# A change to a kernel

A Trainium2 kernel in raw Bass. Each change is traced through the code before it is run; then its result is given, and at the end why.

## The inputs

From the reference program:

~~~python
kernel_name = 'mk_conv_preact_d2_conv_nchw192_r2_73b36b'
_drawn_inputs = setup_inputs
def setup_inputs(seed: int=0):
    np.random.seed(seed)
    _w = jnp.asarray
    def _rec_inputs():
        import jax
        import jax.numpy as jnp
        _gk = jax.random.key(seed)
        x = -0.0001836 + 1 * jax.random.normal(jax.random.fold_in(_gk, 1), (4, 96, 128, 128), jnp.float32)
        return x
    x = _rec_inputs()
    def _L0_conv_setup():
        import jax, jax.numpy as jnp
        import numpy as np
        B, C, H, W = (8, 96, 128, 128)
        def _dwconv(x, w, pad):
            return jax.lax.conv_general_dilated(x, w, window_strides=(1, 1), padding=[(pad, pad), (pad, pad)], dimension_numbers=('NCHW', 'OIHW', 'NCHW'), feature_group_count=x.shape[1])
        key = jax.random.key(seed)
        k1, k2, k3, k4, k5 = jax.random.split(key, 5)
        x = jax.random.normal(k1, (B, C, H, W), dtype=jnp.float32)
        w1 = jax.random.normal(k2, (C, 1, 1, 1), dtype=jnp.float32) * 0.1
        w3 = jax.random.normal(k3, (C, 1, 3, 3), dtype=jnp.float32) * 0.1
        w5 = jax.random.normal(k4, (C, 1, 5, 5), dtype=jnp.float32) * 0.1
        alpha = jax.random.normal(k5, (4,), dtype=jnp.float32)
        return {'x': x, 'w1': w1, 'w3': w3, 'w5': w5, 'alpha': alpha}
    _L0_conv_all = _L0_conv_setup()
    _L0_conv_in = {k: v for k, v in _L0_conv_all.items() if k in ('w1', 'w3', 'w5', 'alpha')}
    del _L0_conv_all
    def _L1_conv_setup():
        import jax, jax.numpy as jnp
        import numpy as np
        from jax import lax
        key = jax.random.key(seed)
        k1, k2, k3 = jax.random.split(key, 3)
        B, C, H, W = (16, 96, 64, 64)
        x = jax.random.normal(k1, (B, C, H, W), dtype=jnp.float32)
        fan_in = 9.0
        bound = 1.0 / np.sqrt(fan_in)
        w = jax.random.uniform(k2, (1, 1, 3, 3), jnp.float32, -bound, bound)
        b = jax.random.uniform(k3, (1,), jnp.float32, -bound, bound)
        return {'x': x, 'w': w, 'b': b}
    _L1_conv_all = _L1_conv_setup()
    _L1_conv_in = {k: v for k, v in _L1_conv_all.items() if k in ('w', 'b')}
    del _L1_conv_all
    return {'x': x, 'L0_conv_w1': _L0_conv_in['w1'], 'L0_conv_w3': _L0_conv_in['w3'], 'L0_conv_w5': _L0_conv_in['w5'], 'L0_conv_alpha': _L0_conv_in['alpha'], 'L1_conv_w': _L1_conv_in['w'], 'L1_conv_b': _L1_conv_in['b']}
def setup_inputs(seed=0):
    import zlib
    import numpy as np
    out = dict(_drawn_inputs(seed))
    spreads = {}
    factors = {}
    for name, (base, spread) in spreads.items():
        noise = np.random.default_rng([zlib.crc32(name.encode()), seed]).standard_normal(out[name].shape)
        drawn = base * np.exp(spread * noise) if base else spread * noise
        out[name] = jnp.asarray(drawn.astype(out[name].dtype))
    for name, factor in factors.items():
        out[name] = (out[name] * factor).astype(out[name].dtype)
    return out
~~~

## The kernel

This version passes the check below. Parts that the changes do not touch are left out, as marked.

~~~python
import concourse.bass as bass
from concourse import mybir
from contextlib import ExitStack
def preact_conv_stack(nc: bass.Bass, x: bass.AP, w1: bass.AP, w3: bass.AP, w5: bass.AP, alpha: bass.AP,
                      w_b: bass.AP, b_b: bass.AP, out: bass.AP):
    fp32 = mybir.dt.float32
    fp16 = mybir.dt.float16
    bf16 = mybir.dt.bfloat16
    i32 = mybir.dt.int32
    ALU = mybir.AluOpType
    ACT = mybir.ActivationFunctionType
    AX = mybir.AxisListType
    NB, C, H, W = x.shape
    GROUPS = 32
    CG = C // GROUPS
    NU = GROUPS // 2
    P = H
    R = H // 2
    K5 = 5
    PAD = K5 // 2
    WP = W + 2 * PAD
    NM = 2 * K5
    TOEP = 2 * R - 1
    NK = C + 1
    GN_EPS = 1e-5
    SUB = CG * W
    ROW = NB * CG * WP
    EDGE = ROW - 2 * PAD
    HX, HY, HBIAS = 60, 18, 32
    HROWS = (HX, HBIAS + 3)
    FAR = (2, 1)
    TAPS = (range(K5), range(1, K5 - 1))
    NX = 4
    NQ = NU + 3
    NF = 2
    WIN = 8
    RUN = (R + R // WIN - 1) * NM
    G_SCALE = 256.0
    W_SCALE = 2.0 ** 14
    ONE = 2.0 ** 15
    NCROSS = 3
    X, Y = 0, 1
    LO, HI = slice(0, R), slice(R, P)
    HALVES = (LO, HI)
    ctx = ExitStack()
    with ctx:
        def sb(name, shape, dt=fp32):
            return ctx.enter_context(nc.sbuf_tensor(name, shape, dt))
        def sem(name):
            return ctx.enter_context(nc.semaphore(name))
        diag_dram = nc.dram_tensor("diag_scratch", [NK, WIN, RUN], fp16, kind="Internal").ap()
        edge_dram = [nc.dram_tensor(f"edge_scratch{s}", [2, 2, 2, 2, FAR[s], ROW], fp16, kind="Internal").ap() for s in (X, Y)]
        tap_dram = [nc.dram_tensor(f"tap_scratch{s}", [2, 2, 2, 2 * FAR[s] * len(TAPS[s]), ROW], fp16, kind="Internal").ap()
                    for s in (X, Y)]
        k_w1 = sb("k_w1", [NK, 1])
        k_w3 = sb("k_w3", [NK, 3, 3])
        k_w5 = sb("k_w5", [NK, K5, K5])
        k_alpha = sb("k_alpha", [NK, 4])
        k_b = sb("k_b", [NK, 1])
        kern = sb("kern", [NK, K5, K5])
# ... lines 61 to 75 left out
        ones_mean = sb("ones_mean", [P, R])
# ... lines 77 to 84 left out
        gn = [sb(f"gn{s}", [P, 2, 2, 2, NB, CG, WP], fp16) for s in "XY"]
        gn_hi = [t[:, :, 0, :, :, :, :] for t in gn]
        gn_lo = [t[:, :, 1, :, :, :, :] for t in gn]
        halo = [sb(f"halo{s}", [P, 2, NB, CG, WP], fp16) for s in "XY"]
        cross = sb("cross", [P, NCROSS, NB, W])
        stats = sb("stats", [P, 2, 2, NB, 2, 6])
        mean = sb("mean", [P, 2 * NB])
        dev = sb("dev", [P, 8 * NB])
        var = sb("var", [P, 2 * NB])
        std = sb("std", [P, 2 * NB])
        r0 = sb("r0", [P, 2 * NB])
        newton = sb("newton", [P, 2 * NB])
        g_mul = sb("g_mul", [P, 2, 2 * NB])
        g_add = sb("g_add", [P, 2, 2 * NB])
        ps = ctx.enter_context(nc.psum_tensor("ps", [P, CG, 2, 4 * W], fp32))
        ps_h = ctx.enter_context(nc.psum_tensor("ps_h", [P, 4 * W], fp32))
        ps_s = ctx.enter_context(nc.psum_tensor("ps_s", [P, 4 * W], fp32))
        k_in = sem("k_in")
        k_rest = sem("k_rest")
        diag_zero = sem("diag_zero")
        ident_ready = sem("ident_ready")
        picks_zero = sem("picks_zero")
        halo_w_zero = sem("halo_w_zero")
        halo_ones = sem("halo_ones")
        k_step = sem("k_step")
        picks_ready = sem("picks_ready")
        halo_w_made = sem("halo_w_made")
# ... lines 112 to 118 left out
        x_first_in = [sem(f"x_first_in{b}") for b in range(NB)]
        x_unit_in = [sem(f"x_unit_in{n}") for n in range(1, 4)]
        x_in = [sem(f"x_in{r}") for r in range(NX)]
        band_in = [sem(f"band_in{p}") for p in range(2)]
        stored = [sem(f"stored{r}") for r in range(NX)]
        edges_landed = [sem(f"edges_landed{s}") for s in "XY"]
        edges_spread_out = [sem(f"edges_spread_out{s}") for s in "XY"]
        halo_in = [[sem(f"halo_in{s}{p}") for p in range(2)] for s in "XY"]
        conv_done = [sem("conv1_done"), sem("conv2_done")]
        evac_done = [sem("evac1_done"), sem("evac2_done")]
        cross_out = sem("cross_out")
        cross_added = sem("cross_added")
        stats_done = sem("stats_done")
# ... lines 132 to 134 left out
        std_done = sem("std_done")
        norm_step = sem("norm_step")
        affine_ready = sem("affine_ready")
        hi_done = [sem(f"hi_done{s}") for s in "XY"]
        f_done = [sem(f"f_done{s}") for s in "XY"]
        lo_split_done = [sem(f"lo_split_done{s}") for s in "XY"]
        lo_done = [sem(f"lo_done{s}") for s in "XY"]
        NORM_OPS = 7
        WARM_UP = 11
        LAST = NU - 1
        LAG = 2
        PERIODS = NU + LAG
        block = ctx.enter_context(nc.Block())
        def first_channel(i, g):
            return 4 * CG * (i // 2) + 2 * CG * g + CG * (i % 2)
        def x_of(i):
            return xt[:, (i // 2) % NX, :, i % 2, :, :, :]
        def q_of(s, i):
            if s == Y:
                return i + 3
            return i if i < 3 else i + 1
        def unit_of(s, n):
            i = n - 3 if s == Y else n if n < 3 else n - 1
            return i if 0 <= i < NU and q_of(s, i) == n else None
        def f_slot(s, i, b):
            if split(s, i):
                return (NF * s + b) % (2 * NF)
            return NF * s + (NB * i + b) % NF
        def halo_landed(n):
            return 64 * (n // 2 + 1)
        def split(s, i):
            return (s, i) in ((X, 0), (Y, LAST))
        def edges_out(eng, s, i):
            p = i % 2
            pitch = gn[s][0:1, 0, 0, 0, 0, 0, :].ap[0][0]
            eng.wait_ge(lo_done[s], NB * (i + 1))
            if split(s, i):
                eng.wait_ge(lo_split_done[s], 2)
            eng.wait_ge(hi_done[s], NB * (i + 1))
            for side in range(2):
                if s == X:
                    for g in range(2):
                        row = R * g + (0, R - 2)[side]
                        src = gn[s][row:row + 2, p, :, 1 - side, :, :, :].rearrange("r h b c w -> r h (b c w)")
                        eng.dma_start(edge_dram[s][p, g, :, side, :, :].rearrange("h r e -> r h e"), src).then_inc(edges_landed[s], 16)
                else:
                    row = (0, R - 1)[side]
                    src = gn[s][row:row + 1, p, :, 1 - side, :, :, :]
                    eng.dma_start(edge_dram[s][p, :, :, side, 0, :],
                                  bass.AP(src.tensor, src.offset, [[R * pitch, 2], [2 * ROW, 2], [1, ROW]]))\
                       .then_inc(edges_landed[s], 16)
        def edges_spread(eng, s, i):
            p = i % 2
            taps = TAPS[s]
            eng.wait_ge(edges_landed[s], (64, 32)[s] * (i + 1))
            src = edge_dram[s][p, 0, 0, 0, 0:1, :]
            dst = tap_dram[s][p, 0, 0, 0:1, :]
            rows = 8 * FAR[s]
            eng.dma_start(bass.AP(dst.tensor, dst.offset, [[len(taps) * ROW, rows], [ROW, len(taps)], [1, EDGE]]),
                          bass.AP(src.tensor, src.offset + taps[0], [[ROW, rows], [1, len(taps)], [1, EDGE]]))\
               .then_inc(edges_spread_out[s], 16)
        def edges_in(eng, s, i):
            p = i % 2
            n = 2 * FAR[s] * len(TAPS[s])
            eng.wait_ge(edges_spread_out[s], 16 * (i + 1))
            if i >= 2:
                eng.wait_ge(conv_done[s], 4 * CG * (i - 1))
            for g in range(2):
                eng.dma_start(halo[s][R * g:R * g + 2 * n, p, :, :, :].rearrange("r b c w -> r (b c w)")[:, 0:EDGE],
                              tap_dram[s][p, g, :, :, 0:EDGE].rearrange("h r e -> (h r) e")).then_inc(halo_in[s][p], 16)
                eng.dma_start(halo[s][R * g + 2 * n:R * g + 3 * n, p, :, :, :].rearrange("r b c w -> r (b c w)")[:, 0:EDGE],
                              tap_dram[s][p, g, 0, :, 0:EDGE]).then_inc(halo_in[s][p], 16)
        def load_unit(eng, n, b, done):
            for g in range(2):
                c = first_channel(n, g)
                eng.dma_start(xt[HALVES[g], (n // 2) % NX, b, n % 2, :, :, :].rearrange("p c e w -> p (c e) w"),
                              x[b, c:c + CG, :, :].rearrange("c (e p) w -> p (c e) w", e=2)).then_inc(done, 16)
        def load_pair(eng, m, b):
            for g in range(2):
                c = first_channel(2 * m, g)
                eng.dma_start(xt[HALVES[g], m % NX, b, :, :, :, :].rearrange("p u c e w -> p (u c e) w"),
                              x[b, c:c + 2 * CG, :, :].rearrange("c (e p) w -> p (c e) w", e=2)).then_inc(x_in[m % NX], 16)
        def store_unit(eng, n, b):
            for g in range(2):
                c = first_channel(n, g)
                eng.dma_start(out[b, c:c + CG, :, :].rearrange("c (e p) w -> p (c e) w", e=2),
                              xt[HALVES[g], (n // 2) % NX, b, n % 2, :, :, :].rearrange("p c e w -> p (c e) w"))\
                   .then_inc(stored[(n // 2) % NX], 16)
        def store_pair(eng, m, b):
            for g in range(2):
                c = first_channel(2 * m, g)
                eng.dma_start(out[b, c:c + 2 * CG, :, :].rearrange("c (e p) w -> p (c e) w", e=2),
                              xt[HALVES[g], m % NX, b, :, :, :, :].rearrange("p u c e w -> p (u c e) w"))\
                   .then_inc(stored[m % NX], 16)
        @block.sync
        def _(sp):
# ... lines 231 to 237 left out
            def save_runs(rows, to, done):
                src = diag[rows, R - R // WIN:R, :]
                dst = diag_dram[to:to + 1, :, :]
                n = rows.stop - rows.start
                sp.dma_start(bass.AP(dst.tensor, dst.offset, [[2 * WIN * RUN, n], [RUN, WIN], [1, RUN]]),
                             bass.AP(src.tensor, src.offset, [[src.ap[0][0], n], [-(R // WIN) * NM, WIN], [1, RUN]]))\
                  .then_inc(done, 16)
            def save_pair(m, done):
                for g in range(2):
                    k = first_channel(2 * m, g)
                    save_runs(slice(k, k + 2 * CG), 4 * CG * m + g, done)
            def load_band(i):
                m = i // 2
                sp.wait_ge(k_out if m else k_first_out, 32 * max(m, 1))
                if i >= 2:
                    sp.wait_ge(conv_done[X], 4 * CG * (i - 1))
                for c in range(CG):
                    k = 4 * CG * m + 2 * (CG * (i % 2) + c)
                    win = diag_dram[k:k + 1, :, :]
                    sp.dma_start(band5[:, i % 2, c, :],
                                 bass.AP(win.tensor, win.offset + (R // WIN - 1) * NM,
                                         [[RUN, 2 * WIN], [-NM, R // WIN], [1, R * NM]])).then_inc(band_in[i % 2], 16)
# ... lines 260 to 266 left out
            sp.wait_ge(k_last_out, 16)
            win = diag_dram[C:NK, :, :]
            for rows in HALVES:
                sp.dma_start(band3[rows, :], bass.AP(win.tensor, win.offset + (R // WIN - 1) * NM,
                                                     [[RUN, WIN], [-NM, R // WIN], [1, R * NM]])).then_inc(band3_in, 16)
            load_band(1)
            edges_spread(sp, X, 0)
            save_pair(1, k_out)
            edges_in(sp, X, 0)
            sp.wait_ge(halo_ones, 1)
            for b in range(NB):
                load_unit(sp, 3, b, x_unit_in[2])
            def unit_ready(n):
                sp.wait_ge(evac_done[Y], CG * (n + 1))
                sp.wait_ge(cross_added, NCROSS * (n + 1))
            def in_and_out(j, batches):
                m = (j + 3) // 2 if j % 2 else j // 2 - LAG
                for b in batches:
                    if j % 2 and 2 <= m < NU // 2:
                        if m >= NX:
                            sp.wait_ge(stored[m % NX], 128 * (m // NX))
                        load_pair(sp, m, b)
                    elif j % 2 == 0 and m >= 0:
                        unit_ready(2 * m + 1)
                        store_pair(sp, m, b)
                    elif j == PERIODS - 1:
                        unit_ready(LAST - 1)
                        store_unit(sp, LAST - 1, b)
            for j in range(PERIODS):
                y = j - LAG
                if 1 <= j < NU:
                    edges_in(sp, X, j)
                if 0 <= y < LAST:
                    edges_out(sp, Y, y)
                if 1 <= j < LAST:
                    load_band(j + 1)
                if j % 2 == 0 and 2 <= j < NU - 2:
                    save_pair(j // 2 + 1, k_out)
                if 0 <= y < LAST:
                    edges_spread(sp, Y, y)
                in_and_out(j, (0,))
                if 0 <= y < LAST:
                    edges_in(sp, Y, y)
                in_and_out(j, (1,))
                if j + 1 < NU:
                    edges_out(sp, X, j + 1)
                in_and_out(j, (2,))
                if j + 1 < NU:
                    edges_spread(sp, X, j + 1)
                in_and_out(j, (3,))
            unit_ready(LAST)
            for b in (0, 1):
                store_unit(sp, LAST, b)
            for r in range(NX):
                sp.wait_ge(stored[r], 256 if r < NX - 1 else 384)
        @block.tensor
        def _(pe):
            def tiles(s, c, weights, moving, first, last):
                for half in range(2):
                    for rows in HALVES:
                        to = rows if half == 0 else (HI if rows == LO else LO)
                        mm = nc.tensor.matmul(ps[to, c, half, :], weights(rows, half), moving(rows, half),
                                              start=first, stop=last)
                        if last:
                            mm.then_inc(conv_done[s], 1)
            def conv(s, i, c, only=None, statistics=None, mean_at=1, var_at=7):
# ... lines 333 to 353 left out
                for n, (t, m, src) in enumerate(parts):
# ... lines 355 to 360 left out
                    if c == 0 and src is gn_lo[s] and t == taps[0]:
                        pe.wait_ge(lo_done[s], NB * (i + 1))
                        if split(s, i):
                            pe.wait_ge(lo_split_done[s], 2)
                    def band(rows, half):
                        return band5[rows, p, c, m::NM] if s == X else band3[rows, m::NM]
                    tiles(s, c, band, lambda rows, half: src[rows, p, half, :, c, t:t + W], n == 0, False)
            def edge(s, i, c):
                if c == 0:
                    pe.wait_ge(halo_in[s][i % 2], halo_landed(i))
                def used(rows):
                    return slice(rows.start, rows.start + HROWS[s])
                tiles(s, c, lambda rows, half: halo_w[s][used(rows), CG * i + c, half, :] if s == X else halo_w[s][used(rows), half, :],
                      lambda rows, half: halo[s][used(rows), i % 2, :, c, 0:W], False, True)
            def mean_product(n):
                if n > 0:
                    pe.wait_ge(norm_step, NORM_OPS * (n - 1) + 3)
                pe.wait_ge(stats_done, n + 1)
                for rows in HALVES:
                    nc.tensor.matmul(ps_s[rows, 0:8 * NB], ones_mean[rows, :],
                                     stats[rows, n % 2, :, :, :, :].rearrange("h s b e (d t) -> h (s b e d) t", d=2)[:, :, 1],
                                     start=True, stop=True).then_inc(mean_done, 1)
            def var_product(n):
                pe.wait_ge(dev_done, n + 1)
                for rows in HALVES:
                    nc.tensor.matmul(ps_s[rows, 0:24 * NB], ones_var[rows, :],
                                     stats[rows, n % 2, :, :, :, :].rearrange("h s b e t -> h (s b e t)"),
                                     start=True, stop=True).then_inc(var_done, 1)
            def halo_weights():
                pe.wait_ge(ident_ready, 3)
                pe.wait_ge(picks_ready, 9)
                for g, rows in enumerate(HALVES):
                    def of_half(t):
                        return t[:, 0:C].rearrange("k (m g u) -> k m g u", g=2, u=2 * CG)[:, :, g, :]
                    for q in range(4):
                        nc.tensor.matmul(ps_h[rows, 64 * q:64 * q + NU * CG], pick_x[:, q, :], of_half(ident),
                                         start=True, stop=True)
                    for q in range(3):
                        nc.tensor.matmul(ps_h[rows, 256 + 4 * q:257 + 4 * q], pick_y[:, q, :], ident[:, C:NK],
                                         start=True, stop=True)
                    nc.tensor.matmul(ps_h[rows, 320:320 + NU * CG], k_unscale[:, :], of_half(identb),
                                     start=True, stop=True)
                    nc.tensor.matmul(ps_h[rows, 320 + NU * CG:321 + NU * CG], k_unscale[:, :], identb[:, C:NK],
                                     start=True, stop=True).then_inc(halo_w_made, 1)
            pe.wait_ge(const_ready, 3)
            for _ in range(WARM_UP):
                nc.tensor.matmul(ps[LO, 2, 0, 0:R], ones_mean[LO, :], ones_mean[LO, :], start=True, stop=True)
            mean_product(0)
            var_product(0)
            pe.wait_ge(pads_zero, 8)
            halo_weights()
            for i in range(PERIODS):
                if i == 0:
                    for c in range(CG):
                        conv(X, i, c, "hi")
                    mean_product(1)
                    conv(X, i, 0, "lo")
                    var_product(1)
                    for c in range(1, CG):
                        conv(X, i, c, "lo")
                    pe.wait_ge(halo_w_ready, 9)
                    mean_product(2)
                    for c in range(CG):
# ... lines 424 to 451 left out
        def _(act):
            with nc.allow_non_contiguous_dma(reason="a few small weights"):
                act.dma_start(k_w3[0:C, :, :], w3.rearrange("c a h w -> c (a h) w")).then_inc(k_in, 16)
                act.dma_start(k_alpha[0:C, :], alpha.rearrange("(a n) -> a n", a=1).to_broadcast([C, 4])).then_inc(k_in, 16)
            for b in range(2):
                load_unit(act, 0, b, x_first_in[b])
            act.wait_ge(const_ready, 3)
            nc.scalar.activation(warm[:, :], eps_t[:, :], ACT.Sqrt)
            def root(n):
                act.wait_ge(norm_step, NORM_OPS * n + 3)
                nc.scalar.activation(std[:, :], var[:, :], ACT.Sqrt, bias=eps_t[:, 0:1]).then_inc(std_done, 1)
            def normalize(s, i, batches=range(NB), both=True):
                n = q_of(s, i)
                at = NB * s
                act.wait_ge(affine_ready, n + 1)
                if i == 0:
                    act.wait_ge(pads_zero, 8)
                if i >= 2:
                    act.wait_ge(conv_done[s], 4 * CG * (i - 1))
                for b in batches:
                    k = NB * i + b
                    by = dict(bias=g_add[:, n % 2, at + b:at + b + 1], scale=g_mul[:, n % 2, at + b:at + b + 1])
                    src = x_of(i)[:, b, :, :, :]
                    if both:
                        if k >= NF:
                            act.wait_ge(lo_done[s], k - NF + 1)
                        if i == 1 - s:
                            act.wait_ge(lo_done[X], NB)
                            act.wait_ge(lo_split_done[X], 2)
                        nc.scalar.activation(gn_f[:, f_slot(s, i, b), :, :, :], src, ACT.Identity, **by)
                    nc.scalar.activation(gn_hi[s][:, i % 2, :, b, :, PAD:PAD + W].rearrange("p e c w -> p c e w"), src,
                                         ACT.Identity, **by).then_inc(hi_done[s], 1)
            def cross_over(i, c):
                act.wait_ge(conv_done[Y], 4 * CG * i + 4 * (c + 1))
                if i >= 1:
                    act.wait_ge(cross_added, NCROSS * (i - 1) + c + 1)
                for to, frm in ((LO, HI), (HI, LO)):
                    cr = nc.scalar.activation(cross[to, c, :, :].rearrange("p b w -> p (b w)"), ps[frm, c, 1, :], ACT.Identity,
                                              scale=unscale[frm, NU * CG:NU * CG + 1])
                cr.then_inc(cross_out, 1)
            def halo_weights():
                act.wait_ge(halo_w_made, 2)
                act.wait_ge(halo_w_zero, 1)
                nc.scalar.copy(unscale[:, :], ps_h[:, 320:321 + NU * CG]).then_inc(halo_w_ready, 1)
                made = ps_h[:, 0:256].rearrange("p (q n) -> p n q", q=4)
                for q in range(4):
                    nc.scalar.copy(halo_w[X][:, :, (1, 1, 0, 0)[q], (0, 1, R - 2, R - 1)[q]], made[:, 0:NU * CG, q])\
                      .then_inc(halo_w_ready, 1)
                for q, half, at in ((0, 1, slice(0, 1)), (2, 1, slice(1, R)), (1, 0, slice(R - 1, R)), (2, 0, slice(0, R - 1))):
                    nc.scalar.copy(halo_w[Y][:, half, at], ps_h[:, 256 + 4 * q:257 + 4 * q].to_broadcast([P, at.stop - at.start]))\
                      .then_inc(halo_w_ready, 1)
            root(0)
            normalize(X, 0, both=False)
            halo_weights()
            for b in range(NB):
                load_unit(act, 2, b, x_unit_in[1])
            root(1)
            normalize(X, 1)
            root(2)
            normalize(X, 2)
            root(3)
# ... lines 513 to 525 left out
                    normalize(Y, j - 1, both=j < NU)
                    cross_over(y, 0)
                    cross_over(y, 1)
            for c in range(2, NCROSS):
                cross_over(LAST - 1, c)
            edges_out(act, Y, LAST)
            edges_spread(act, Y, LAST)
            edges_in(act, Y, LAST)
            for c in range(NCROSS):
                cross_over(LAST, c)
            act.wait_ge(evac_done[Y], CG * NU)
            act.wait_ge(cross_added, NCROSS * NU)
            for b in (2, 3):
                store_unit(act, LAST, b)
        @block.vector
        def _(dve):
            for t in (k_w1[C:NK, :], k_w5[C:NK, :, :], k_alpha[C:NK, 0:2], k_alpha[C:NK, 3:4], k_b[0:C, :]):
                nc.vector.memset(t, 0.0).then_inc(k_rest, 1)
            nc.vector.memset(k_alpha[C:NK, 2:3], 1.0).then_inc(k_rest, 1)
            nc.vector.memset(ones_mean[:, :], 1.0 / (4 * R)).then_inc(const_ready, 1)
            nc.vector.memset(ones_var[:, :], 1.0 / (4 * R * SUB // 2)).then_inc(const_ready, 1)
            for s in (X, Y):
                for p in range(2):
                    for at in (0, PAD + W):
                        nc.vector.memset(gn[s][:, p, :, :, :, :, at:at + PAD].rearrange("h k e b c w -> h (k e b c) w"), 0.0)\
                          .then_inc(pads_zero, 1)
            nc.vector.memset(eps_t[:, :], GN_EPS).then_inc(const_ready, 1)
            nc.vector.memset(stats[:, :, :, :, :, :], 0.0).then_inc(const_ready, 1)
            nc.vector.memset(halo_w[X][:, :, :, :], 0.0).then_inc(halo_w_zero, 1)
            nc.vector.memset(pick_x[:, :, :], 0.0).then_inc(picks_zero, 1)
            nc.vector.memset(pick_y[:, :, :], 0.0).then_inc(picks_zero, 1)
            def stats_of(at, i, b):
                if i == 0 and b == 0 and at == X:
                    dve.wait_ge(const_ready, 4)
                flat = x_of(i)[:, b, :, :, :].rearrange("p c e w -> p (c e w)")
                for e in range(2):
                    st = nc.vector.bn_stats(stats[:, q_of(at, i) % 2, at, b, e, :], flat[:, SUB * e:SUB * (e + 1)])
                return st
            def deviations(n):
                halves = stats[:, n % 2, :, :, :, :].rearrange("h s b e (d t) -> h (s b) (e d) t", d=2)[:, :, :, 1]
                dve.wait_ge(mean_done, 2 * (n + 1))
                nc.vector.tensor_reduce(mean[:, :], ps_s[:, 0:8 * NB].rearrange("h (b e) -> h b e", e=4),
                                        AX.X, ALU.add).then_inc(norm_step, 1)
                dve.wait_ge(norm_step, NORM_OPS * n + 1)
                by_sub = dev[:, :].rearrange("h (b e) -> h b e", e=4)
                mean_of = mean[:, :].unsqueeze(2).to_broadcast([P, 2 * NB, 4])
                nc.vector.tensor_tensor(by_sub, halves, mean_of, ALU.subtract).then_inc(norm_step, 1)
                dve.wait_ge(norm_step, NORM_OPS * n + 2)
                nc.vector.scalar_tensor_tensor(out=halves, in0=by_sub, scalar=float(SUB // 2), in1=by_sub,
                                               op0=ALU.mult, op1=ALU.mult).then_inc(dev_done, 1)
            def affine(n):
                dve.wait_ge(var_done, 2 * (n + 1))
                sums = ps_s[:, 0:24 * NB].rearrange("h (b e t) -> h b e t", e=4, t=3)[:, :, :, 1:3]
                nc.vector.tensor_reduce(var[:, :], sums, AX.XY, ALU.add).then_inc(norm_step, 1)
                dve.wait_ge(std_done, n + 1)
                nc.vector.reciprocal(r0[:, :], std[:, :]).then_inc(norm_step, 1)
                dve.wait_ge(norm_step, NORM_OPS * n + 4)
                nc.vector.scalar_tensor_tensor(out=newton[:, :], in0=var[:, :], scalar=GN_EPS, in1=r0[:, :],
                                               op0=ALU.add, op1=ALU.mult).then_inc(norm_step, 1)
                dve.wait_ge(norm_step, NORM_OPS * n + 5)
                nc.vector.scalar_tensor_tensor(out=newton[:, :], in0=newton[:, :], scalar=-0.5 * G_SCALE, in1=r0[:, :],
                                               op0=ALU.mult, op1=ALU.mult).then_inc(norm_step, 1)
                dve.wait_ge(norm_step, NORM_OPS * n + 6)
                for s in (X, Y):
                    last = unit_of(s, n - 2)
                    if last is not None:
                        dve.wait_ge(hi_done[s], NB * (last + 1))
                nc.vector.scalar_tensor_tensor(out=g_mul[:, n % 2, :], in0=newton[:, :], scalar=1.5 * G_SCALE, in1=r0[:, :],
                                               op0=ALU.add, op1=ALU.mult).then_inc(norm_step, 1)
                dve.wait_ge(norm_step, NORM_OPS * n + 7)
                nc.vector.scalar_tensor_tensor(out=g_add[:, n % 2, :], in0=mean[:, :], scalar=-1.0, in1=g_mul[:, n % 2, :],
                                               op0=ALU.mult, op1=ALU.mult).then_inc(affine_ready, 1)
            def evacuate(s, i, c, parts=(0, 1, 2)):
                dve.wait_ge(conv_done[s], 4 * CG * i + 4 * (c + 1))
                at = CG * i + c if s == X else NU * CG
                moved = s == Y and c < NCROSS
                if moved and 0 not in parts:
                    return
                if moved:
                    parts = (0,)
                for n in parts:
                    rows, half = ((slice(0, P), 0), (LO, 1), (HI, 1))[n]
                    frm = rows if half == 0 else (HI if rows == LO else LO)
                    here = x_of(i)[rows, :, c, half, :]
                    ev = nc.vector.scalar_tensor_tensor(
                        out=here, in0=ps[frm, c, half, :].rearrange("h (b w) -> h b w", b=NB),
                        scalar=unscale[rows, at:at + 1], in1=here, op0=ALU.mult, op1=ALU.add)
                if n == 2 or moved:
                    ev.then_inc(evac_done[s], 1)
            def whole_part(s, i):
                n = q_of(s, i)
                at = NB * s
                dve.wait_ge(affine_ready, n + 1)
                if i == LAST:
                    dve.wait_ge(lo_done[X], NB * NU)
                    dve.wait_ge(lo_done[Y], NB * LAST)
                for b in range(NB):
                    nc.vector.tensor_scalar(gn_f[:, f_slot(s, i, b), :, :, :], x_of(i)[:, b, :, :, :],
                                            g_mul[:, n % 2, at + b:at + b + 1], g_add[:, n % 2, at + b:at + b + 1],
                                            ALU.mult, ALU.add).then_inc(f_done[s], 1)
            def low_split(s, i):
                for b in (1, 3):
                    dve.wait_ge(hi_done[s], NB * i + b + 1)
                    dve.wait_ge(f_done[s], b + 1)
                    nc.vector.tensor_tensor(gn_lo[s][:, i % 2, :, b, :, PAD:PAD + W].rearrange("p e c w -> p c e w"),
                                            gn_f[:, f_slot(s, i, b), :, :, :],
                                            gn_hi[s][:, i % 2, :, b, :, PAD:PAD + W].rearrange("p e c w -> p c e w"),
                                            ALU.subtract).then_inc(lo_split_done[s], 1)
            def x_stats(i, b):
                if i == 0:
                    dve.wait_ge(x_first_in[b], 32)
                elif i < 4:
                    if b == 0:
                        dve.wait_ge(x_unit_in[i - 1], 128)
                elif b == 0:
                    m = i // 2
                    dve.wait_ge(x_in[m % NX], 128 * (m // NX + (1 if m % NX >= 2 else 0)))
                return stats_of(X, i, b)
            def x_stats_of_all(i):
                for b in range(NB):
                    st = x_stats(i, b)
                return st
            def y_stats(i):
                dve.wait_ge(evac_done[X], CG * (i + 1))
                for b in range(NB):
                    st = stats_of(Y, i, b)
                st.then_inc(stats_done, 1)
# ... lines 653 to 740 left out
        def _(pool):
# ... lines 742 to 749 left out
            def low_split(s, i):
                pool.wait_ge(pads_zero, 8)
                for b in (0, 2):
                    pool.wait_ge(hi_done[s], NB * i + b + 1)
                    pool.wait_ge(f_done[s], b + 1)
                    nc.gpsimd.tensor_tensor(gn_lo[s][:, i % 2, :, b, :, PAD:PAD + W].rearrange("p e c w -> p c e w"),
                                            gn_f[:, f_slot(s, i, b), :, :, :],
                                            gn_hi[s][:, i % 2, :, b, :, PAD:PAD + W].rearrange("p e c w -> p c e w"),
                                            ALU.subtract).then_inc(lo_done[s], 2)
            def low_part(s, i, batches=range(NB)):
                if i >= 2:
                    pool.wait_ge(conv_done[s], 4 * CG * (i - 1))
                for b in batches:
                    k = NB * i + b
                    pool.wait_ge(hi_done[s], k + 1)
                    nc.gpsimd.tensor_tensor(gn_lo[s][:, i % 2, :, b, :, PAD:PAD + W].rearrange("p e c w -> p c e w"),
                                            gn_f[:, f_slot(s, i, b), :, :, :],
                                            gn_hi[s][:, i % 2, :, b, :, PAD:PAD + W].rearrange("p e c w -> p c e w"),
                                            ALU.subtract).then_inc(lo_done[s], 1)
            def cross_add(i, c):
                pool.wait_ge(cross_out, NCROSS * i + c + 1)
                here = x_of(i)[:, :, c, 1, :]
                nc.gpsimd.tensor_tensor(here, here, cross[:, c, :, :], ALU.add).then_inc(cross_added, 1)
            mid = diag[:, R - 1 - PAD:R + PAD, :][:, ::-1, :]
            pool.wait_ge(picks_zero, 2)
            pool.wait_ge(k_step, 14)
            pick_rows = pick_x[:, :, 0:HX].rearrange("k q (u s j t) -> k q u s j t", u=3, s=2, t=K5)
            for q, side, js, rows in ((0, 1, 2, 0), (1, 1, 1, 0), (2, 0, 1, 4), (3, 0, 2, 3)):
# ... lines 778 to 818 left out
                        low_part(Y, j - 1)
                    else:
                        low_split(Y, LAST)
                    cross_add(y, 0)
                for c in range(1, NCROSS):
                    cross_add(y, c)
            for c in range(NCROSS):
                cross_add(LAST, c)
_INS = ["x", "L0_conv_w1", "L0_conv_w3", "L0_conv_w5", "L0_conv_alpha", "L1_conv_w", "L1_conv_b"]
def kernel(**inputs):
    import numpy as _np
    import concourse.bacc as _bacc
    from concourse import mybir as _mybir
    from concourse.bass_utils import run_bass_kernel_spmd as _run
    nc = _bacc.Bacc("TRN2", target_bir_lowering=False, num_devices=1)
    arrays, args = {}, []
    for name in _INS:
        a = _np.ascontiguousarray(inputs[name])
        arrays[f"in_{name}_dram"] = a
        args.append(nc.dram_tensor(f"in_{name}_dram", a.shape, _mybir.dt.from_np(a.dtype), kind="ExternalInput").ap())
    args.append(nc.dram_tensor("out_0_dram", inputs["x"].shape, _mybir.dt.float32, kind="ExternalOutput").ap())
    preact_conv_stack(nc, *args)
    r = _run(nc, [arrays], core_ids=[0])
    return r.results[0]["out_0_dram"]
~~~

## The check

Each version is built for the chip and then run in the instruction-level simulator with its race detector on. The run must end, and the outputs must be finite and agree with the reference within bounds. A version can fail by a data race, a semaphore race, a deadlock, NaN or inf, wrong values, a read of memory that it has not written, or a refusal by the build. The simulator fills memory that was never written with NaN and refuses most reads of bytes that still belong to an earlier tile.

## Change 1, to the kernel above

~~~diff
--- before.py
+++ after.py
@@ -50,8 +50,6 @@
             return ctx.enter_context(nc.semaphore(name))
         diag_dram = nc.dram_tensor("diag_scratch", [NK, WIN, RUN], fp16, kind="Internal").ap()
         edge_dram = [nc.dram_tensor(f"edge_scratch{s}", [2, 2, 2, 2, FAR[s], ROW], fp16, kind="Internal").ap() for s in (X, Y)]
-        tap_dram = [nc.dram_tensor(f"tap_scratch{s}", [2, 2, 2, 2 * FAR[s] * len(TAPS[s]), ROW], fp16, kind="Internal").ap()
-                    for s in (X, Y)]
         k_w1 = sb("k_w1", [NK, 1])
         k_w3 = sb("k_w3", [NK, 3, 3])
         k_w5 = sb("k_w5", [NK, K5, K5])
@@ -88,16 +86,16 @@
         halo = [sb(f"halo{s}", [P, 2, NB, CG, WP], fp16) for s in "XY"]
         cross = sb("cross", [P, NCROSS, NB, W])
         stats = sb("stats", [P, 2, 2, NB, 2, 6])
-        mean = sb("mean", [P, 2 * NB])
-        dev = sb("dev", [P, 8 * NB])
         var = sb("var", [P, 2 * NB])
         std = sb("std", [P, 2 * NB])
-        r0 = sb("r0", [P, 2 * NB])
         newton = sb("newton", [P, 2 * NB])
         g_mul = sb("g_mul", [P, 2, 2 * NB])
         g_add = sb("g_add", [P, 2, 2 * NB])
         ps = ctx.enter_context(nc.psum_tensor("ps", [P, CG, 2, 4 * W], fp32))
         ps_h = ctx.enter_context(nc.psum_tensor("ps_h", [P, 4 * W], fp32))
+        mean = ps_h[:, 384:384 + 2 * NB]
+        r0 = ps_h[:, 400:400 + 2 * NB]
+        dev = ps_h[:, 416:416 + 8 * NB]
         ps_s = ctx.enter_context(nc.psum_tensor("ps_s", [P, 4 * W], fp32))
         k_in = sem("k_in")
         k_rest = sem("k_rest")
@@ -122,7 +120,6 @@
         band_in = [sem(f"band_in{p}") for p in range(2)]
         stored = [sem(f"stored{r}") for r in range(NX)]
         edges_landed = [sem(f"edges_landed{s}") for s in "XY"]
-        edges_spread_out = [sem(f"edges_spread_out{s}") for s in "XY"]
         halo_in = [[sem(f"halo_in{s}{p}") for p in range(2)] for s in "XY"]
         conv_done = [sem("conv1_done"), sem("conv2_done")]
         evac_done = [sem("evac1_done"), sem("evac2_done")]
@@ -139,7 +136,7 @@
         f_done = [sem(f"f_done{s}") for s in "XY"]
         lo_split_done = [sem(f"lo_split_done{s}") for s in "XY"]
         lo_done = [sem(f"lo_done{s}") for s in "XY"]
-        NORM_OPS = 7
+        NORM_OPS = 8
         WARM_UP = 11
         LAST = NU - 1
         LAG = 2
@@ -160,6 +157,10 @@
             if split(s, i):
                 return (NF * s + b) % (2 * NF)
             return NF * s + (NB * i + b) % NF
+        def crossed(i, c):
+            return c < NCROSS if i < LAST else c >= CG - 2
+        def crossed_to(i):
+            return sum(crossed(n, c) for n in range(i + 1) for c in range(CG))
         def halo_landed(n):
             return 64 * (n // 2 + 1)
         def split(s, i):
@@ -183,27 +184,21 @@
                     eng.dma_start(edge_dram[s][p, :, :, side, 0, :],
                                   bass.AP(src.tensor, src.offset, [[R * pitch, 2], [2 * ROW, 2], [1, ROW]]))\
                        .then_inc(edges_landed[s], 16)
-        def edges_spread(eng, s, i):
+        def edges_in(eng, s, i):
             p = i % 2
             taps = TAPS[s]
+            rows = 2 * FAR[s]
+            n = rows * len(taps)
             eng.wait_ge(edges_landed[s], (64, 32)[s] * (i + 1))
-            src = edge_dram[s][p, 0, 0, 0, 0:1, :]
-            dst = tap_dram[s][p, 0, 0, 0:1, :]
-            rows = 8 * FAR[s]
-            eng.dma_start(bass.AP(dst.tensor, dst.offset, [[len(taps) * ROW, rows], [ROW, len(taps)], [1, EDGE]]),
-                          bass.AP(src.tensor, src.offset + taps[0], [[ROW, rows], [1, len(taps)], [1, EDGE]]))\
-               .then_inc(edges_spread_out[s], 16)
-        def edges_in(eng, s, i):
-            p = i % 2
-            n = 2 * FAR[s] * len(TAPS[s])
-            eng.wait_ge(edges_spread_out[s], 16 * (i + 1))
             if i >= 2:
                 eng.wait_ge(conv_done[s], 4 * CG * (i - 1))
             for g in range(2):
-                eng.dma_start(halo[s][R * g:R * g + 2 * n, p, :, :, :].rearrange("r b c w -> r (b c w)")[:, 0:EDGE],
-                              tap_dram[s][p, g, :, :, 0:EDGE].rearrange("h r e -> (h r) e")).then_inc(halo_in[s][p], 16)
-                eng.dma_start(halo[s][R * g + 2 * n:R * g + 3 * n, p, :, :, :].rearrange("r b c w -> r (b c w)")[:, 0:EDGE],
-                              tap_dram[s][p, g, 0, :, 0:EDGE]).then_inc(halo_in[s][p], 16)
+                src = edge_dram[s][p, g, 0, 0, 0:1, :]
+                for at, parts in ((0, 2), (2, 1)):
+                    eng.dma_start(halo[s][R * g + at * n:R * g + (at + parts) * n, p, :, :, :]
+                                  .rearrange("r b c w -> r (b c w)")[:, 0:EDGE],
+                                  bass.AP(src.tensor, src.offset + taps[0], [[ROW, parts * rows], [1, len(taps)], [1, EDGE]]))\
+                       .then_inc(halo_in[s][p], 16)
         def load_unit(eng, n, b, done):
             for g in range(2):
                 c = first_channel(n, g)
@@ -270,15 +265,14 @@
                 sp.dma_start(band3[rows, :], bass.AP(win.tensor, win.offset + (R // WIN - 1) * NM,
                                                      [[RUN, WIN], [-NM, R // WIN], [1, R * NM]])).then_inc(band3_in, 16)
             load_band(1)
-            edges_spread(sp, X, 0)
+            edges_in(sp, X, 0)
             save_pair(1, k_out)
-            edges_in(sp, X, 0)
             sp.wait_ge(halo_ones, 1)
             for b in range(NB):
                 load_unit(sp, 3, b, x_unit_in[2])
             def unit_ready(n):
                 sp.wait_ge(evac_done[Y], CG * (n + 1))
-                sp.wait_ge(cross_added, NCROSS * (n + 1))
+                sp.wait_ge(cross_added, crossed_to(n))
             def in_and_out(j, batches):
                 m = (j + 3) // 2 if j % 2 else j // 2 - LAG
                 for b in batches:
@@ -294,8 +288,6 @@
                         store_unit(sp, LAST - 1, b)
             for j in range(PERIODS):
                 y = j - LAG
-                if 1 <= j < NU:
-                    edges_in(sp, X, j)
                 if 0 <= y < LAST:
                     edges_out(sp, Y, y)
                 if 1 <= j < LAST:
@@ -303,16 +295,13 @@
                 if j % 2 == 0 and 2 <= j < NU - 2:
                     save_pair(j // 2 + 1, k_out)
                 if 0 <= y < LAST:
-                    edges_spread(sp, Y, y)
-                in_and_out(j, (0,))
-                if 0 <= y < LAST:
                     edges_in(sp, Y, y)
-                in_and_out(j, (1,))
+                in_and_out(j, (0, 1))
                 if j + 1 < NU:
                     edges_out(sp, X, j + 1)
                 in_and_out(j, (2,))
                 if j + 1 < NU:
-                    edges_spread(sp, X, j + 1)
+                    edges_in(sp, X, j + 1)
                 in_and_out(j, (3,))
             unit_ready(LAST)
             for b in (0, 1):
@@ -374,7 +363,7 @@
                       lambda rows, half: halo[s][used(rows), i % 2, :, c, 0:W], False, True)
             def mean_product(n):
                 if n > 0:
-                    pe.wait_ge(norm_step, NORM_OPS * (n - 1) + 3)
+                    pe.wait_ge(norm_step, NORM_OPS * (n - 1) + 4)
                 pe.wait_ge(stats_done, n + 1)
                 for rows in HALVES:
                     nc.tensor.matmul(ps_s[rows, 0:8 * NB], ones_mean[rows, :],
@@ -409,6 +398,8 @@
             var_product(0)
             pe.wait_ge(pads_zero, 8)
             halo_weights()
+            for _ in range(WARM_UP):
+                nc.tensor.matmul(ps[LO, 2, 0, 0:R], ones_mean[LO, :], ones_mean[LO, :], start=True, stop=True)
             for i in range(PERIODS):
                 if i == 0:
                     for c in range(CG):
@@ -458,7 +449,7 @@
             act.wait_ge(const_ready, 3)
             nc.scalar.activation(warm[:, :], eps_t[:, :], ACT.Sqrt)
             def root(n):
-                act.wait_ge(norm_step, NORM_OPS * n + 3)
+                act.wait_ge(norm_step, NORM_OPS * n + 4)
                 nc.scalar.activation(std[:, :], var[:, :], ACT.Sqrt, bias=eps_t[:, 0:1]).then_inc(std_done, 1)
             def normalize(s, i, batches=range(NB), both=True):
                 n = q_of(s, i)
@@ -484,7 +475,7 @@
             def cross_over(i, c):
                 act.wait_ge(conv_done[Y], 4 * CG * i + 4 * (c + 1))
                 if i >= 1:
-                    act.wait_ge(cross_added, NCROSS * (i - 1) + c + 1)
+                    act.wait_ge(cross_added, NCROSS * (i - 1) + min(c, NCROSS - 1) + 1)
                 for to, frm in ((LO, HI), (HI, LO)):
                     cr = nc.scalar.activation(cross[to, c, :, :].rearrange("p b w -> p (b w)"), ps[frm, c, 1, :], ACT.Identity,
                                               scale=unscale[frm, NU * CG:NU * CG + 1])
@@ -503,6 +494,7 @@
             root(0)
             normalize(X, 0, both=False)
             halo_weights()
+            act.wait_ge(x_unit_in[0], 96)
             for b in range(NB):
                 load_unit(act, 2, b, x_unit_in[1])
             root(1)
@@ -529,12 +521,11 @@
             for c in range(2, NCROSS):
                 cross_over(LAST - 1, c)
             edges_out(act, Y, LAST)
-            edges_spread(act, Y, LAST)
             edges_in(act, Y, LAST)
-            for c in range(NCROSS):
+            for c in range(CG - 2, CG):
                 cross_over(LAST, c)
             act.wait_ge(evac_done[Y], CG * NU)
-            act.wait_ge(cross_added, NCROSS * NU)
+            act.wait_ge(cross_added, crossed_to(LAST))
             for b in (2, 3):
                 store_unit(act, LAST, b)
         @block.vector
@@ -564,41 +555,43 @@
             def deviations(n):
                 halves = stats[:, n % 2, :, :, :, :].rearrange("h s b e (d t) -> h (s b) (e d) t", d=2)[:, :, :, 1]
                 dve.wait_ge(mean_done, 2 * (n + 1))
-                nc.vector.tensor_reduce(mean[:, :], ps_s[:, 0:8 * NB].rearrange("h (b e) -> h b e", e=4),
+                nc.vector.tensor_reduce(mean, ps_s[:, 0:8 * NB].rearrange("h (b e) -> h b e", e=4),
                                         AX.X, ALU.add).then_inc(norm_step, 1)
                 dve.wait_ge(norm_step, NORM_OPS * n + 1)
-                by_sub = dev[:, :].rearrange("h (b e) -> h b e", e=4)
-                mean_of = mean[:, :].unsqueeze(2).to_broadcast([P, 2 * NB, 4])
+                by_sub = dev.rearrange("h (b e) -> h b e", e=4)
+                mean_of = mean.unsqueeze(2).to_broadcast([P, 2 * NB, 4])
                 nc.vector.tensor_tensor(by_sub, halves, mean_of, ALU.subtract).then_inc(norm_step, 1)
                 dve.wait_ge(norm_step, NORM_OPS * n + 2)
-                nc.vector.scalar_tensor_tensor(out=halves, in0=by_sub, scalar=float(SUB // 2), in1=by_sub,
+                nc.vector.tensor_tensor(halves, halves, mean_of, ALU.subtract).then_inc(norm_step, 1)
+                dve.wait_ge(norm_step, NORM_OPS * n + 3)
+                nc.vector.scalar_tensor_tensor(out=halves, in0=by_sub, scalar=float(SUB // 2), in1=halves,
                                                op0=ALU.mult, op1=ALU.mult).then_inc(dev_done, 1)
             def affine(n):
                 dve.wait_ge(var_done, 2 * (n + 1))
                 sums = ps_s[:, 0:24 * NB].rearrange("h (b e t) -> h b e t", e=4, t=3)[:, :, :, 1:3]
                 nc.vector.tensor_reduce(var[:, :], sums, AX.XY, ALU.add).then_inc(norm_step, 1)
                 dve.wait_ge(std_done, n + 1)
-                nc.vector.reciprocal(r0[:, :], std[:, :]).then_inc(norm_step, 1)
-                dve.wait_ge(norm_step, NORM_OPS * n + 4)
-                nc.vector.scalar_tensor_tensor(out=newton[:, :], in0=var[:, :], scalar=GN_EPS, in1=r0[:, :],
+                nc.vector.reciprocal(r0, std[:, :]).then_inc(norm_step, 1)
+                dve.wait_ge(norm_step, NORM_OPS * n + 5)
+                nc.vector.scalar_tensor_tensor(out=newton[:, :], in0=var[:, :], scalar=GN_EPS, in1=r0,
                                                op0=ALU.add, op1=ALU.mult).then_inc(norm_step, 1)
-                dve.wait_ge(norm_step, NORM_OPS * n + 5)
-                nc.vector.scalar_tensor_tensor(out=newton[:, :], in0=newton[:, :], scalar=-0.5 * G_SCALE, in1=r0[:, :],
+                dve.wait_ge(norm_step, NORM_OPS * n + 6)
+                nc.vector.scalar_tensor_tensor(out=newton[:, :], in0=newton[:, :], scalar=-0.5 * G_SCALE, in1=r0,
                                                op0=ALU.mult, op1=ALU.mult).then_inc(norm_step, 1)
-                dve.wait_ge(norm_step, NORM_OPS * n + 6)
+                dve.wait_ge(norm_step, NORM_OPS * n + 7)
                 for s in (X, Y):
                     last = unit_of(s, n - 2)
                     if last is not None:
                         dve.wait_ge(hi_done[s], NB * (last + 1))
-                nc.vector.scalar_tensor_tensor(out=g_mul[:, n % 2, :], in0=newton[:, :], scalar=1.5 * G_SCALE, in1=r0[:, :],
+                nc.vector.scalar_tensor_tensor(out=g_mul[:, n % 2, :], in0=newton[:, :], scalar=1.5 * G_SCALE, in1=r0,
                                                op0=ALU.add, op1=ALU.mult).then_inc(norm_step, 1)
-                dve.wait_ge(norm_step, NORM_OPS * n + 7)
-                nc.vector.scalar_tensor_tensor(out=g_add[:, n % 2, :], in0=mean[:, :], scalar=-1.0, in1=g_mul[:, n % 2, :],
+                dve.wait_ge(norm_step, NORM_OPS * n + 8)
+                nc.vector.scalar_tensor_tensor(out=g_add[:, n % 2, :], in0=mean, scalar=-1.0, in1=g_mul[:, n % 2, :],
                                                op0=ALU.mult, op1=ALU.mult).then_inc(affine_ready, 1)
             def evacuate(s, i, c, parts=(0, 1, 2)):
                 dve.wait_ge(conv_done[s], 4 * CG * i + 4 * (c + 1))
                 at = CG * i + c if s == X else NU * CG
-                moved = s == Y and c < NCROSS
+                moved = s == Y and crossed(i, c)
                 if moved and 0 not in parts:
                     return
                 if moved:
@@ -767,7 +760,7 @@
                                             gn_hi[s][:, i % 2, :, b, :, PAD:PAD + W].rearrange("p e c w -> p c e w"),
                                             ALU.subtract).then_inc(lo_done[s], 1)
             def cross_add(i, c):
-                pool.wait_ge(cross_out, NCROSS * i + c + 1)
+                pool.wait_ge(cross_out, crossed_to(i - 1) + sum(crossed(i, k) for k in range(c + 1)))
                 here = x_of(i)[:, :, c, 1, :]
                 nc.gpsimd.tensor_tensor(here, here, cross[:, c, :, :], ALU.add).then_inc(cross_added, 1)
             mid = diag[:, R - 1 - PAD:R + PAD, :][:, ::-1, :]
@@ -822,7 +815,7 @@
                     cross_add(y, 0)
                 for c in range(1, NCROSS):
                     cross_add(y, c)
-            for c in range(NCROSS):
+            for c in range(CG - 2, CG):
                 cross_add(LAST, c)
 _INS = ["x", "L0_conv_w1", "L0_conv_w3", "L0_conv_w5", "L0_conv_alpha", "L1_conv_w", "L1_conv_b"]
 def kernel(**inputs):
~~~

### Trace

1. Hunks in order.
 - `tap_dram` removed.
 - `mean`, `r0`, `dev` move from SBUF to columns 384-391, 400-407 and 416-447 of PSUM tensor `ps_h`.
 - `edges_spread_out` removed; `NORM_OPS` goes from 7 to 8.
 - `crossed` and `crossed_to` added.
 - `edges_spread` folded into `edges_in`, which reads `edge_dram` directly.
 - Sync: `edges_in(X, ...)` moves earlier; `unit_ready` uses `crossed_to`.
 - Tensor: `mean_product` threshold 4; eleven more warm-up matmuls into `ps[LO, 2, 0, 0:R]`.
 - Scalar: `root` threshold 4; `cross_over` wait uses `min`; new `act.wait_ge(x_unit_in[0], 96)`; the last unit crosses `c` = 1, 2 only.
 - Vector: one more op in `deviations`; `moved` uses `crossed`.
 - Pool: the `cross_add` wait and last loop change.

2. Removed names. The printed users of `tap_dram`, `edges_spread` and `edges_spread_out` are all edited. Left-out lines 260-266 could hold another, which cannot be seen.

3. The new source in `edges_in`. For X, `FAR` 2 gives rows = 4, taps 0..4, n = 20; the first DMA writes 40 halo rows from 8 edge rows, the second 20 rows from the 4 rows of h = 0. The total of 60 equals `HX`. For Y, rows = 2, taps 1..3, n = 6, total 18 = `HY`. The highest element for X is 4 + EDGE - 1 = ROW - 1, inside the row. For Y it is 3 + EDGE - 1 = ROW - 2. The two-dim destination against a three-dim source has the form of `load_band`'s DMA. Four DMAs give 64 per unit, matching `halo_landed`.

4. Can `edges_out(s, i+2)` overwrite `edge_dram[p]` while `edges_in(s, i)` still reads it, now that the spread wait is gone? `edges_out(i+2)` waits for `hi_done[s]` of unit i+2. `normalize(i+2)` waits `conv_done[s] >= 12*(i+1)`, which counts unit i's last matmuls in `edge`. That one waits `halo_in`, so the reads had landed. Ordered for i = 0, a middle unit and the last; closed.

5. `edges_landed`: on sync each `edges_in` waits for all increments issued so far, 64*(i+1) or 32*(i+1). For unit 15 the scalar queue issues `edges_out` after `cross_over(14, 2)`, which waits `conv_done[Y]` 180; that follows `halo_in` of unit 14 and so sync's wait of 480. Closed.

6. Does earlier `edges_in(X, j+1)` block sync for ever? It needs `conv_done[X] >= 12*j`, the same count that `normalize` and `low_part` of unit j+1 already needed before `edges_out(X, j+1)` could pass. No new dependence.

7. Norm counters. Per n: mean 1, by_sub 2, halves 3, var 4, r0 5, two newtons 6 and 7, g_mul 8. Waits are +1, +2, +3, then root +4, +5, +6, +7, +8. `mean_product(n)` waits 8*(n-1)+4, after var has read `ps_s`. For n = 0 and n = 1 (8 to 16) they agree. Centring `halves` in place and multiplying with `by_sub` gives the same square, and each step waits for its producer.

8. Operand legality. The Trainium skill's PSUM page allows VectorE one tensor input from PSUM. by_sub: `halves` SBUF, mean PSUM. Square: `by_sub` PSUM, `halves` SBUF. newton: `var` or `newton` SBUF with `r0` PSUM. g_add: mean PSUM, `g_mul` SBUF. All are fp32 writes. Legal.

9. Who else uses bank `ps_h`? `halo_weights` on the tensor engine writes columns up to 368; scalar reads them. Bytes are disjoint, but the PSUM page says that engines collide by bank and quadrant. Vector's `r0` in `affine(0)` follows `var_done`; the tensor engine's `halo_weights` follows `var_product(0)`, waiting for `ident_ready`, `picks_ready` and `pads_zero`. The vector program's position of `affine(0)` against those is left out. Scalar's nine copies of `ps_h` follow `normalize(X, 0)`; `deviations(1)` follows `mean_product(1)`, which comes after conv hi. The tensor engine's printed wait on `halo_w_ready` comes only before `mean_product(2)`, so no printed wait orders those copies before `deviations(1)` writes the same bank. About 120 matmuls of 512 columns lie between, so an overlap in time is unlikely. This is a possible bank conflict, not a byte overlap.

10. Cross counters. CG = NCROSS = 3. `crossed_to(0)` = 3, `crossed_to(14)` = 45, `crossed_to(15)` = 47. Unit 15: `cross_out` waits are 46 for c = 1 and 47 for c = 2, and two `cross_over` calls deliver them. The `cross_over` waits are 44 and 45, available after unit 14. `crossed_to(-1)` = 0. Channel 0 of unit 15 now runs parts 0, 1, 2 on vector and increments at n == 2, if the left-out call passes all parts. Counts close on the printed lines.

11. The added warm-ups write `ps[LO, 2, 0, 0:R]` before the first conv on the same in-order engine; nothing reads them.

12. `act.wait_ge(x_unit_in[0], 96)`. Who increments it? `x_stats(1, 0)` waits `x_unit_in[0]` for 128, and `load_unit` issues two DMAs of 16 per batch, so four batches give eight DMAs and 128. The new wait asks for 96 of 128. Which six DMAs meet it? The Trainium skill's DMA page says that each DMA's increments arrive from engines that finish independently, that completion is not FIFO per issuing engine, and that a wait on a shared semaphore can be filled by a later DMA's early increments. So 96 can be reached by many mixes of the eight.

13. Does anything restrict the mix? That would need the last batch issued only after this wait, and no printed line does that; the issuing lines are left out. Elsewhere the printed DMA waits take the full issued total: `x_first_in[b]` 32 with one semaphore per batch, `halo_in` split by parity, `stored` in 128s, `k_out` in 32s. Only the new wait stops in the middle of an outstanding group. No data hangs on it (it paces unit 2's loads), so values would stay right, but the wait itself is one that different increments can meet.

14. Weighing. Addressing, counts, reuse and operands close. Two faults remain: the partial wait at 96 of 128, present on every schedule with the loads in flight, and the bank sharing in `ps_h`, which depends on timing or on detection by bank. The first ranks higher. The forecast is a semaphore race at `x_unit_in[0]`, with the bank conflict as the next possibility.

Verdict before the run: it fails with a semaphore race (chance of passing: 27 in 100).

### Result

The version failed with a data race.

~~~text
PsumBankConflict: PSUM bank conflict (core 0): DVE WRITE(ps_h) and the earlier PE WRITE(ps_h) both use PSUM bank 6, partitions 0-31, and nothing orders them: the earlier instruction is PE instruction #24 and engine DVE is only synchronized with PE instructions through #15.
Prior Instruction I-748 :  PE Matmult out=[dt.float32@ps_h_set+368:[[512, 64], [1, 1]]] in=[dt.bfloat16@identb_set+96:[[97, 97], [1, 1]], dt.bfloat16@k_unscale_set:[[64, 97], [1, 64]]] start_tensor_calc=True stop_tensor_calc=True tile_size=(128, 64) tile_position=(0, 0)  update:S[halo_w_made]++1
Current Instruction I-6964 : DVE Reciprocal wait:S[std_done]>=1 out=[dt.float32@ps_h_set+400:[[512, 128], [1, 8]]] in=[dt.float32@std_set:[[8, 128], [1, 8]]]  update:S[norm_step]++1
~~~

## Trying a fix

Step 9 names it: `Reciprocal` writes `r0` (`ps_h` column 400, bank 6) unordered with PE #24, `halo_weights`'s column 368. PE must wait for `affine_ready`, and `deviations(1)` for nine `halo_w_ready`; both keep PSUM placement, every bank being taken. Steps 12-13's 96 becomes 128.

~~~diff
--- before.py
+++ after.py
@@ -377,4 +377,5 @@
                                      start=True, stop=True).then_inc(var_done, 1)
             def halo_weights():
+                pe.wait_ge(affine_ready, 1)
                 pe.wait_ge(ident_ready, 3)
                 pe.wait_ge(picks_ready, 9)
@@ -495,5 +496,5 @@
             normalize(X, 0, both=False)
             halo_weights()
-            act.wait_ge(x_unit_in[0], 96)
+            act.wait_ge(x_unit_in[0], 128)
             for b in range(NB):
                 load_unit(act, 2, b, x_unit_in[1])
@@ -556,4 +557,6 @@
                 halves = stats[:, n % 2, :, :, :, :].rearrange("h s b e (d t) -> h (s b) (e d) t", d=2)[:, :, :, 1]
                 dve.wait_ge(mean_done, 2 * (n + 1))
+                if n == 1:
+                    dve.wait_ge(halo_w_ready, 9)
                 nc.vector.tensor_reduce(mean, ps_s[:, 0:8 * NB].rearrange("h (b e) -> h b e", e=4),
                                         AX.X, ALU.add).then_inc(norm_step, 1)
~~~

`affine(0)` finishes with `ps_h` before `halo_weights` writes, and the scalar copies finish before `deviations(1)` writes. No cycle shows: the message puts the reciprocal's dependence at PE #15, before `halo_weights`, and `mean_done` 4 already follows it. Waiting for 128 leaves no uncounted load increment; its issuers are left out, so a cycle there is only unlikely. A hidden fault in left-out evacuation or queue lines remains the main risk. Chance of passing: 80 in 100.

The patched version passed the check.

The pass confirms the orders added around `ps_h`: `affine(0)` before `halo_weights`, and scalar's copies before `deviations(1)`. The patch cures the fault and keeps the scratch in PSUM; it gives up the overlap of `halo_weights` with `affine(0)`. The three hunks ran together, so neither the wait for `halo_w_ready` nor the rise from 96 to 128 is proven necessary. The patched version was not run on a chip.

## Why change 1 failed

The deciding rule is on the Trainium skill's PSUM page: two engines must be kept apart by bank and quadrant, whichever columns they use. Before the change `mean`, `r0` and `dev` lay in SBUF, so the vector engine's scratch shared no bank with `halo_weights`.

A chip can be harmed where the two overlap in time: that page measures a collision error even at disjoint columns, and finds that a colliding VectorE write is mostly dropped.

The trace in hindsight. Step 9 reached the right bank and even set "Vector's `r0` in `affine(0)` follows `var_done`" beside "`halo_weights` follows `var_product(0)`". It then left that pair for a later one, scalar's copies against `deviations(1)`, and graded that one "unlikely" by counting matmuls. The check asks for order, not likely timing. The printed `dve.wait_ge(std_done, n + 1)` reaches PE only through `var_done`, and the waits printed in `halo_weights` named nothing that `affine` raises.

Step 14 then ranked the wait at 96 first, as "present on every schedule with the loads in flight". Step 13 had just found that no data hangs on it and that its issuing lines are left out, so the printed lines do not support that certainty. A wait that stops short is safe where the uncounted increments are ordered after it or after the counted ones, and those lines would decide that; step 13 asked only for the first of these two orders. Whether the checker objects to 96 is not known: the bank conflict ended the first run, and the patched version waits for 128. The counter and operand checks in steps 7, 8 and 10 recount correctly.

To carry over. When scratch operands move from SBUF into a PSUM bank that another engine uses, pair every new access with every access of that bank and quadrant by the other engines, and find the wait, or the chain of waits, that orders each pair; disjoint columns and a large gap in time close nothing.
